# A change to a kernel

A Trainium2 kernel in raw Bass. Each change is traced through the code before it is run; then its result is given, and at the end why.

## The inputs

From the reference program:

~~~python
kernel_name = 'mk_conv_preact_d1_conv_nchw64_r2_933e22'
~~~

The reference program's inputs, by name, type and shape:

~~~text
x: float32 [4, 32, 128, 128]
L0_conv_qw: float32 [32, 32, 3, 3]
L0_conv_qb: float32 [32]
L0_conv_kw: float32 [32, 32, 3, 3]
L0_conv_kb: float32 [32]
L0_conv_vw: float32 [32, 32, 3, 3]
L0_conv_vb: float32 [32]
L0_conv_gq: float32 [128]
L0_conv_bq: float32 [128]
L0_conv_gk: float32 [128]
L0_conv_bk: float32 [128]
L0_conv_gv: float32 [128]
L0_conv_bv: float32 [128]
L0_conv_bias_table: float32 [225, 8]
L0_conv_proj_w: float32 [128, 128]
L0_conv_proj_b: float32 [128]
L0_conv_c1w: float32 [32, 32, 3, 3]
L0_conv_c1b: float32 [32]
L0_conv_c2w: float32 [32, 32, 3, 3]
L0_conv_c2b: float32 [32]
~~~

## The kernel

This version passes the check below. Parts that the changes do not touch are left out, as marked.

~~~python
from contextlib import ExitStack
import numpy as np
import concourse.bass as bass
from concourse import mybir
F32 = mybir.dt.float32
F16 = mybir.dt.float16
BF16 = mybir.dt.bfloat16
ALU = mybir.AluOpType
ACT = mybir.ActivationFunctionType
AX = mybir.AxisListType
RMAX = bass.bass_isa.ReduceOp.max
P = 128
B, C, IMG = 4, 32, 128
WIN = 16
TS = WIN // 2
TOK = TS * TS
E = 4 * C
HEADS = 8
HD = E // HEADS
HP = HEADS // 2
NROW = IMG // WIN
NWIN = IMG // WIN
PAIRS = NROW * NWIN // 2
G = IMG // 2
NT = G * G
HROWS = WIN + 2
HWIN = HROWS * TS
QKV = 3 * E
VW = 2 * HD + 1
GN_EPS = 1e-5
LN_EPS = 1e-5
SCALE = (C // HEADS) ** -0.5
XN_UP = 64.0
W_TOP = 16.0
QK_TOP = 8192.0
F16_TOP = 60000.0
LN_BOUND = float(E) ** 0.5
GN_BOUND = float(IMG)
GQ, BQ, GK, BK, GV, BV, PB, C1B, EVEN, ODD, C2B = range(11)
NVEC = 11
# ... lines 41 to 44 left out
NXF = 4
def conv_attention(nc, x_al, x_sh, wqkv, bqkv, bias_t, proj_t, vecs, w1, w2, ident, sel_mean, sel_ones, out):
    with ExitStack() as ctx:
        def sb(name, shape, dt=F32):
            return ctx.enter_context(nc.sbuf_tensor(name, shape, dt))
        def psum(name, shape, dt=F32):
            return ctx.enter_context(nc.psum_tensor(name, shape, dt))
        def sem(name):
            return ctx.enter_context(nc.semaphore(name))
        y_ps = [psum(f"y_ps{i}", [P, 512]) for i in range(2)]
        t_ps = psum("t_ps", [P, 2, 2, P])
        s_ps = psum("s_ps", [P, 2, 512])
        pt_ps = psum("pt_ps", [P, HP, P])
        o_ps = psum("o_ps", [P, HP, 2, VW])
        ox_ps = psum("ox_ps", [P, 512])
        vec = sb("vec", [P, NVEC])
        idf = sb("idf", [P, P])
        selm = sb("selm", [P, P])
        ones_f = sb("ones_f", [P, P])
# ... lines 64 to 69 left out
        b_tmp = sb("b_tmp", [P, QKV], BF16)
        biasS = sb("biasS", [P, 2, HP * TOK])
        projw = sb("projw", [P, P])
        projg = sb("projg", [P, P])
# ... lines 74 to 95 left out
        qk_aff = sb("qk_aff", [P, 4])
        s_inv = sb("s_inv", [P, 1])
        neg_half = sb("neg_half", [P, 4])
        pbias = sb("pbias", [P, 1])
# ... lines 100 to 103 left out
        gmv = sb("gmv", [P, 2])
        xn_aff = sb("xn_aff", [P, 2])
        gm = sb("gm", [P, 8])
        xr = sb("xr", [P, G, G])
# ... lines 108 to 126 left out
        v_bd = [sb(f"v_bd{i}", [P, HP, 2, VW]) for i in range(8)]
        sc = [sb(f"sc{i}", [P, HP, 2, TOK]) for i in range(4)]
        mx = [sb(f"mx{i}", [P, HP, 2]) for i in range(2)]
        pt = [sb(f"pt{i}", [P, HP, P]) for i in range(2)]
        rs = [sb(f"rs{i}", [P, HP, 2]) for i in range(2)]
        on = [sb(f"on{i}", [P, 2, HP, HD]) for i in range(2)]
        qk_t = [sb(f"qk_t{i}", [P, 2, 2 * P]) for i in range(2)]
        q_hi = [sb(f"q_hi{i}", [P, 4, 2, TOK], F16) for i in range(2)]
# ... lines 135 to 181 left out
        qk_hi_done = sem("qk_hi_done")
        qk_split = sem("qk_split")
        scores_done = sem("scores_done")
        biased = sem("biased")
        maxed = sem("maxed")
        shifted = sem("shifted")
        exped = sem("exped")
        ptr_done = sem("ptr_done")
        pt_copied = sem("pt_copied")
        pv_done = sem("pv_done")
        sums_inv = sem("sums_inv")
        normed = sem("normed")
        ot_done = sem("ot_done")
        ot_copied = sem("ot_copied")
        proj_done = sem("proj_done")
        xr_added = sem("xr_added")
        c1_done = sem("c1_done")
        gelu_done = sem("gelu_done")
        h_border = sem("h_border")
        c2_done = sem("c2_done")
        xf_loaded = [sem(f"xf_loaded{i}") for i in range(NXF)]
        res_added = sem("res_added")
        ln_pow = sem("ln_pow")
        h_rows = sem("h_rows")
        h_raw = sem("h_raw")
        scores_bank = sem("scores_bank")
        y_ready = sem("y_ready")
        stored = [sem(f"stored{i}") for i in range(NXF)]
        RES0 = 1
        FIRST, BODY, BODIES = 4, 8, 2
        HEAD = range(-4, 0)
        EPILOGUE = range(FIRST + BODY * BODIES, PAIRS + 4)
        head_pair = [hp for bank in range(2) for hp in range(bank, HP, 2)]
        c_ps = [y_ps[0][:, :], y_ps[1][:, :], s_ps[:, 0, :], s_ps[:, 1, :]]
        def head(b, step, tile=None, tile_first=False):
            for i in HEAD:
                if tile is not None and tile_first:
                    tile(b - 1, T2N - len(HEAD) + HEAD.index(i))
                step(i, b * PAIRS, b * (PAIRS // 2), b * NROW, b * (NROW // 2), 0)
                if tile is not None and not tile_first:
                    tile(b - 1, T2N - len(HEAD) + HEAD.index(i))
        def steps(e, b, step, followed):
            for i in range(FIRST):
                step(i, b * PAIRS, b * (PAIRS // 2), b * NROW, b * (NROW // 2), 0, b, followed)
            with e.Fori(0, BODIES) as t:
                for i in range(FIRST, FIRST + BODY):
                    step(i, b * PAIRS + t * BODY, b * (PAIRS // 2) + t * (BODY // 2), b * NROW + t * (BODY // 4),
                         b * (NROW // 2) + t * (BODY // 8), t * (BODY // 4), b, followed)
            for i in EPILOGUE:
                step(i, b * PAIRS, b * (PAIRS // 2), b * NROW, b * (NROW // 2), 0, b, followed)
        def inner(a):
            return slice(1, TS) if a == 0 else slice(0, TS - 1) if a == 3 else slice(0, TS)
        def at_offset(t, a):
            return t[:, a, :].rearrange("p (w i j) -> p w i j", w=NWIN, i=TS)[:, :, inner(a), :]
        def rows_under(t, a):
            g = t[:, :, :].rearrange("p w (i z j) -> p w i z j", z=2, j=TS)
            return g[:, :, a // 2 + inner(a).start:a // 2 + inner(a).stop, a % 2, :]
        def by_head(y):
            return y.rearrange("p (y h x) -> p h y x", y=2, h=HEADS)
# ... lines 241 to 248 left out
        def images(e, image):
            with e.Fori(0, B - 1) as b:
                image(b, True)
            image(B - 1, False)
        def has(n):
            return 0 <= n < PAIRS
        block = ctx.enter_context(nc.Block())
        @block.sync
        def _(sp):
            def load(dst, src, done):
                sp.dma_start(dst[tuple(slice(None) for _ in dst.shape)], src).then_inc(done, 16)
            for dst, src in ((vec, vecs), (wst, wqkv), (bst, bqkv), (ones_f, sel_ones)):
                load(dst, src, loaded_qkv)
            def row(b, r):
                if r >= 2:
                    sp.wait_ge(xn_done, b * NROW + r)
                else:
                    sp.wait_ge(xn_done, b * NROW + 1)
                sp.dma_start(xs[r % 2][:, :, :], x_sh[b, :, r, :].rearrange("p (w t) -> p w t", w=NWIN)).then_inc(
                    loaded_xs[r % 2], 16)
            def reload(b, t):
                sp.wait_ge(stored[t % NXF], (b * (T2N // NXF) + t // NXF + 1) * 16)
                sp.dma_start(xf[t % NXF][:, :], x_al[b, :, 512 * t:512 * (t + 1)]).then_inc(xf_loaded[t % NXF], 16)
            def image(b, followed):
                for r in range(4, NROW):
                    row(b, r)
                if followed:
# ... lines 276 to 279 left out
                for t in range(NXF):
                    reload(b, t)
                if followed:
                    row(b + 1, 2)
                    row(b + 1, 3)
                for t in range(T2N):
                    sp.wait_ge(y_ready, b * T2N + (t + 1) + 1)
                    sp.dma_start(out[b, :, 512 * t:512 * (t + 1)], xf[t % NXF][:, :]).then_inc(stored[t % NXF], 16)
                    if 1 <= t < T2N - NXF + 1:
                        reload(b, t + NXF - 1)
            sp.dma_start(xst[:, :], x_al[0]).then_inc(loaded_xst, 16)
            for dst, src in ((selm, sel_mean), (projw, proj_t), (w1s, w1), (w2s, w2), (idf, ident),
                             (biasS, bias_t)):
                load(dst, src, loaded_consts)
            for r in range(4):
                row(0, r)
            images(sp, image)
            for i in range(NXF):
                sp.wait_ge(stored[i], 16 * B * T2N // NXF + 16)
        @block.vector
        def _(v):
            n = [0]
            def link(ins):
                n[0] += 1
                ins.then_inc(setup_dve, 1)
                v.wait_ge(setup_dve, n[0])
            v.memset(neg_half[:, :], -0.5).then_inc(xr_begun, 1)
            v.memset(wait_slot[:, :], 0.0).then_inc(xn_done, 1)
            v.memset(s_inv[:, :], 0.0).then_inc(res_added, RES0)
            v.memset(pbias[:, :], 0.0).then_inc(y_ready, 1)
            v.memset(up[:, :], 0.0).then_inc(stored[0], 16)
            v.memset(gm[:, :], 0.0).then_inc(stored[1], 16)
            v.memset(w_up[:, :], 0.0).then_inc(stored[2], 16)
            v.memset(y_up[:, :], 0.0).then_inc(stored[3], 16)
            v.wait_ge(loaded_qkv, 16 * 4)
            for t in range(3):
                v.tensor_reduce(amax[:, t:t + 1], wst[:, :, E * t:E * (t + 1)], AX.XY, ALU.max,
                                apply_absolute_value=True)
            v.tensor_reduce(amax[:, A_VEC:A_PROJ], vec[:, 0:C1B + 1].unsqueeze(2), AX.X, ALU.max,
                            apply_absolute_value=True).then_inc(amax_done, 1)
            v.tensor_copy(ones_b[:, :], ones_f[:, :])
            v.wait_ge(setup_pool, 1)
            link(v.tensor_scalar(sw[:, :], amax_all[:, 0:3], 1e-15, None, ALU.max))
            link(v.reciprocal(cw[:, :], sw[:, :]))
            v.tensor_scalar(sw[:, :], cw[:, :], W_TOP, None, ALU.mult).then_inc(w_scaled, 1)
            v.wait_ge(w_scaled, 1)
            link(v.tensor_scalar(cw[:, :], sw[:, :], XN_UP, None, ALU.mult))
            for t in range(3):
                cols = slice(E * t, E * (t + 1))
                v.tensor_scalar(bst[:, cols], bst[:, cols], cw[:, t:t + 1], None, ALU.mult).then_inc(bias_scaled, 1)
            link(v.tensor_tensor(eps_y[:, :], cw[:, :], cw[:, :], ALU.mult))
            def low_weights():
                for t in range(3):
                    cols = slice(E * t, E * (t + 1))
                    v.wait_ge(w_hi_done, t + 1)
                    v.scalar_tensor_tensor(w_lo[:, :, cols], wst[:, :, cols], sw[:, t:t + 1], w_hi[:, :, cols],
                                           ALU.mult, ALU.subtract).then_inc(weights_ready, 1)
            def qk_scales():
                gb = amax_all[:, A_VEC:A_VEC + 4].rearrange("p (j k) -> p j k", k=2)
                v.tensor_scalar(cqk[:, 0:2], gb[:, :, 0], LN_BOUND, 1e-15, ALU.mult, ALU.max)
                link(v.tensor_scalar(eps_y[:, :], eps_y[:, :], LN_EPS, None, ALU.mult))
                link(v.tensor_tensor(cqk[:, 2:4], cqk[:, 0:2], gb[:, :, 1], ALU.add))
                link(v.reciprocal(cqk[:, 0:2], cqk[:, 2:4]))
                v.tensor_tensor(s_inv[:, :], cqk[:, 2:3], cqk[:, 3:4], ALU.mult)
                link(v.tensor_scalar(cqk[:, 0:2], cqk[:, 0:2], QK_TOP, None, ALU.mult))
                v.tensor_scalar(s_inv[:, :], s_inv[:, :], SCALE / (QK_TOP * QK_TOP), None, ALU.mult)
                for j in range(2):
                    v.tensor_scalar(qk_aff[:, 2 * j:2 * j + 2], vec[:, 2 * j:2 * j + 2], cqk[:, j:j + 1], None, ALU.mult)
            def largest():
                v.wait_ge(loaded_consts, 16 * 6)
                v.tensor_reduce(amax[:, A_PROJ:A_PROJ + 1], projw[:, :], AX.X, ALU.max, apply_absolute_value=True)
                v.tensor_reduce(amax[:, A_C1:A_C1 + 1], w1s[:, :, :], AX.XY, ALU.max, apply_absolute_value=True)
                v.tensor_reduce(amax[:, A_C2:A_C2 + 1], w2s[:, :, :], AX.XY, ALU.max, apply_absolute_value=True).then_inc(
                    amax_done, 1)
            def conv_scales():
                v.wait_ge(setup_pool, 2)
                a_vec = lambda k: amax_all[:, A_VEC + k:A_VEC + k + 1]
                v.tensor_scalar(wtop[:, :], amax_all[:, A_C1:A_C2 + 1], 1e-15, None, ALU.max)
                link(v.scalar_tensor_tensor(vb[:, 0:1], a_vec(GV), LN_BOUND, a_vec(BV), ALU.mult, ALU.add))
                v.reciprocal(w_up[:, :], wtop[:, :])
                link(v.scalar_tensor_tensor(vb[:, 1:2], amax_all[:, A_PROJ:A_PROJ + 1], float(E), vb[:, 0:1],
                                            ALU.mult, ALU.mult))
                v.tensor_scalar(w_up[:, :], w_up[:, :], W_TOP, None, ALU.mult)
                link(v.scalar_tensor_tensor(bound[:, 0:1], vb[:, 1:2], GN_BOUND, a_vec(PB), ALU.add, ALU.add))
                link(v.tensor_scalar(bound[:, 1:2], bound[:, 0:1], wtop[:, 0:1], 9.0 * C, ALU.mult, ALU.mult))
                link(v.tensor_scalar(bound[:, 1:2], bound[:, 1:2], a_vec(C1B), 1e-10, ALU.add, ALU.max))
                link(v.reciprocal(up[:, :], bound[:, :]))
                link(v.tensor_scalar(up[:, :], up[:, :], F16_TOP, None, ALU.mult))
# ... lines 368 to 371 left out
                v.wait_ge(setup_pe, 1)
                v.tensor_scalar(pbias[:, :], pt_ps[:, 0, 0:1], vec[:, PB:PB + 1], up[:, 0:1], ALU.add, ALU.mult)
                v.tensor_tensor(c2_scale[:, :], y_down[:, 1:2], up[:, 0:1], ALU.mult).then_inc(c_scales, 1)
                v.wait_ge(c_scales, 1)
            def low_conv_weights():
                for j, (w, hi, lo) in enumerate(((w1s, w1_hi, w1_lo), (w2s, w2_hi, w2_lo))):
                    v.wait_ge(c_hi_done, j + 1)
                    v.scalar_tensor_tensor(lo[:, :, :], w[:, :, :], w_up[:, j:j + 1], hi[:, :, :], ALU.mult,
                                           ALU.subtract).then_inc(c_scaled, 1)
            def stats(b, j):
                if j == 0:
                    v.wait_ge(loaded_xst, 16 * b + 16)
                ins = v.bn_stats(gst[:, j, :], xst[:, 512 * j:512 * (j + 1)])
                if j == 7:
                    ins.then_inc(gn_chain, 1)
            def moments(b):
                v.wait_ge(gn_chain, b * 7 + 1)
                v.tensor_copy(wait_slot[:, :], vec[:, 0:1])
                v.bn_aggr(gmv[:, :], gst[:, :, :]).then_inc(gn_dve, 1)
            def scales(b, meanwhile=None):
                v.wait_ge(gn_pe, b * 2 + 1)
                v.tensor_copy(gm[:, 0:1], ox_ps[:, 0:1]).then_inc(gn_chain, 1)
                v.wait_ge(gn_chain, b * 7 + 2)
                v.tensor_tensor(gm[:, 1:2], gmv[:, 0:1], gm[:, 0:1], ALU.subtract).then_inc(gn_chain, 1)
                v.wait_ge(gn_chain, b * 7 + 3)
                v.scalar_tensor_tensor(gm[:, 2:3], gm[:, 1:2], gm[:, 1:2], gmv[:, 1:2], ALU.mult, ALU.add).then_inc(
                    gn_dve, 1)
                v.wait_ge(gn_pe, b * 2 + 2)
                v.tensor_scalar(gm[:, 3:4], ox_ps[:, 0:1], GN_EPS, None, ALU.add).then_inc(gn_dve, 1)
                if meanwhile is not None:
                    meanwhile()
                v.wait_ge(gn_pool, b + 1)
                v.tensor_scalar(xn_aff[:, 0:1], gm[:, 4:5], XN_UP, None, ALU.mult).then_inc(gn_chain, 1)
                v.wait_ge(gn_chain, b * 7 + 4)
                v.scalar_tensor_tensor(xn_aff[:, 1:2], gm[:, 0:1], -1.0, xn_aff[:, 0:1], ALU.mult, ALU.mult).then_inc(
                    xn_scales, 1)
            def start_scales(b):
                v.tensor_tensor(gm[:, 7:8], gm[:, 4:5], up[:, 0:1], ALU.mult).then_inc(gn_chain, 1)
                v.wait_ge(gn_chain, b * 7 + 5)
                v.tensor_tensor(gm[:, 5:6], gm[:, 0:1], gm[:, 7:8], ALU.mult).then_inc(gn_chain, 1)
                v.wait_ge(gn_chain, b * 7 + 6)
                v.tensor_tensor(gm[:, 6:7], pbias[:, :], gm[:, 5:6], ALU.subtract).then_inc(gn_chain, 1)
                v.wait_ge(gn_chain, b * 7 + 7)
            def row(r, r0):
                v.wait_ge(xn_raw, r0 + (r + 1))
                t = xnf[r % 2][:, :, :].rearrange("p w (i j) -> p w i j", j=TS)
                v.memset(t[0:C, :, 1:HROWS - 1, 0:1], 0.0)
                v.memset(t[3 * C:4 * C, :, 1:HROWS - 1, TS - 1:TS], 0.0).then_inc(xn_done, 1)
            def low(b, t):
                rows = slice(T1R * t, T1R * (t + 1))
                v.wait_ge(gelu_done, b * T1N + (t + 1))
                v.tensor_scalar(h_hi[:, rows, :], hst[t % 6][:, :, :], up[:, 1:2], None, ALU.mult).then_inc(
                    h_hi_done, 1)
                v.wait_ge(h_hi_done, b * T1N + (t + 1))
                v.scalar_tensor_tensor(h_lo[:, rows, :], hst[t % 6][:, :, :], up[:, 1:2], h_hi[:, rows, :],
                                       ALU.mult, ALU.subtract).then_inc(h_split, 1)
            def last_part(r, p0, r0, first=False):
                v.wait_ge(xhi_done, (r0 + r) * 4 + 4)
                if not first:
                    v.wait_ge(conv_done, p0 + (4 * r - 4))
                v.tensor_tensor(at_offset(x_lo[r % 2], 3), rows_under(xnf[r % 2], 3), at_offset(x_hi[r % 2], 3),
                                ALU.subtract).then_inc(xlo_last, 1)
# ... lines 434 to 446 left out
                        ins = v.memset(h[32 * q:32 * q + 32, rows, out_of:out_of + 1], 0.0)
                ins.then_inc(h_border, 1)
            def low_qk(i, h0):
                if has(i + 1):
                    h = (i + 1) // 2
                    v.wait_ge(qk_hi_done, h0 + (h + 1))
                    for par in range(2):
                        v.scalar_tensor_tensor(q_lo[h % 2][:, :, par, :],
                                               qk_t[h % 2][:, 0, :].rearrange("p (w t) -> p w t", w=4),
                                               vec[:, EVEN + par:EVEN + par + 1], q_hi[h % 2][:, :, par, :],
                                               ALU.mult, ALU.subtract)
                    v.tensor_tensor(k_lo[h % 2][:, :], qk_t[h % 2][:, 1, :], k_hi[h % 2][:, :],
                                    ALU.subtract).then_inc(qk_split, 1)
            def step(i, p0, h0, r0, rr0, row0, b=None, followed=False):
                if has(i + 4):
                    m = i + 4
                    v.wait_ge(conv_done, p0 + (m + 1))
                    if m >= 2:
                        v.wait_ge(ln_scales, p0 + (m - 1))
                    for t in range(3):
                        ins = v.bn_stats(ln_st[m % 2][:, t, :], y_ps[m % 2][:, E * t:E * (t + 1)])
                    ins.then_inc(ln_stats, 1)
                    v.wait_ge(ln_stats, p0 + (m + 1))
                    v.tensor_copy(wait_slot[:, :], vec[:, 0:1])
                    for t in range(3):
                        ins = v.bn_aggr(ln_mv[m % 2][:, t, :], ln_st[m % 2][:, t, :])
                    ins.then_inc(ln_moments, 1)
                if i % 4 == 3:
                    low_qk(i, h0)
                if i % 4 == 3 and i >= 7:
                    r = (i - 7) // 4
                    v.wait_ge(proj_done, r0 + (r + 1))
                    if i == 7:
                        v.wait_ge(xr_begun, b * 4 + 5)
                    rows = xr[:, bass.ds((row0 + r) * TS, TS), :].rearrange("p i (w j) -> p w i j", w=NWIN)
                    v.tensor_tensor(rows, rows, ox_ps[:, :].rearrange("p (w i j) -> p w i j", w=NWIN, i=TS),
                                    ALU.add).then_inc(xr_added, 1)
                if has(i):
                    v.wait_ge(scores_done, p0 + (i + 1))
                    if i >= 4:
                        v.wait_ge(ptr_done, p0 + (i - 3))
                    v.scalar_tensor_tensor(sc[i % 4][:, :, :, :].rearrange("p (a h) w k -> p a (h w k)", a=2),
                                           s_ps[:, :, 0:256], s_inv[:, 0:1], biasS[:, :, :],
                                           ALU.mult, ALU.add).then_inc(biased, 1)
                    v.wait_ge(biased, p0 + (i + 1))
                    if i >= 2:
                        v.wait_ge(shifted, p0 + (i - 1))
                    v.tensor_reduce(mx[i % 2][:, :, :], sc[i % 4][:, :, :, :], AX.X, ALU.max).then_inc(maxed, 1)
                if i % 4 == 1:
                    low_qk(i, h0)
                if i % 4 == 3 and 2 <= (i + 9) // 4 < NROW:
                    row((i + 9) // 4, r0)
                if has(i - 2):
                    m = i - 2
                    v.wait_ge(pv_done, p0 + (m + 1))
                    v.reciprocal(rs[m % 2][:, :, :], o_ps[:, :, :, VW - 1]).then_inc(sums_inv, 1)
                    v.wait_ge(sums_inv, p0 + (m + 1))
                    if m >= 2:
                        v.wait_ge(ot_done, p0 + (m - 1))
                    for par in range(2):
                        q = slice(64 * par, 64 * par + 64)
                        ins = v.tensor_tensor(
                            on[m % 2][q, :, :, :],
                            o_ps[q, :, :, HD * par:HD * (par + 1)].rearrange("p h w d -> p w h d"),
                            rs[m % 2][q, :, :].rearrange("p h w -> p w h").unsqueeze(3).to_broadcast(
                                [64, 2, HP, HD]),
                            ALU.mult)
                    ins.then_inc(normed, 1)
                if i % 2 == 0 and has(i + 2):
                    h = (i + 2) // 2
                    v.wait_ge(qkt_done, h0 + (h + 1))
                    if h >= 2:
                        v.wait_ge(scores_done, p0 + (2 * h - 2))
                    for par in range(2):
                        v.tensor_scalar(q_hi[h % 2][:, :, par, :],
                                        qk_t[h % 2][:, 0, :].rearrange("p (w t) -> p w t", w=4),
                                        vec[:, EVEN + par:EVEN + par + 1], None, ALU.mult)
                    v.tensor_copy(k_hi[h % 2][:, :], qk_t[h % 2][:, 1, :]).then_inc(qk_hi_done, 1)
                if i % 4 == 2 and 2 <= (i + 8) // 4 < NROW:
                    last_part((i + 8) // 4, p0, r0)
                if i >= PAIRS - 4 and followed:
                    stats(b + 1, i - (PAIRS - 4))
                for t in low_in.get(i, ()):
                    low(b, t)
            def result(b, t):
                v.wait_ge(c2_done, b * T2N + (t + 1))
                v.scalar_tensor_tensor(yt[t % 2][:, :], c2_bank[t], c2_scale[:, 0:1],
                                       xr[:, T2R * t:T2R * (t + 1), :].rearrange("p i j -> p (i j)"),
                                       ALU.mult, ALU.add).then_inc(res_added, 1)
                v.wait_ge(res_added, b * T2N + (t + 1) + RES0)
                v.wait_ge(xf_biased, b * T2N + (t + 1))
                v.scalar_tensor_tensor(xf[t % NXF][:, :], yt[t % 2][:, :], x_down[:, 0:1], xf[t % NXF][:, :],
                                       ALU.mult, ALU.add).then_inc(y_ready, 1)
            def image(b, followed):
                steps(v, b, step, followed)
# ... lines 542 to 545 left out
                if followed:
                    scales(b + 1)
                    start_scales(b + 1)
                    row(0, (b + 1) * NROW)
                    row(1, (b + 1) * NROW)
                for t in range(BORDER1, T1N):
                    low(b, t)
                border(b, T1N, 2)
                for t in range(T2N - len(HEAD)):
                    if followed and t % 2 == 0:
                        last_part(t // 2, (b + 1) * PAIRS, (b + 1) * NROW)
                    result(b, t)
                if followed:
# ... lines 559 to 578 left out
        def _(pool):
# ... lines 580 to 600 left out
            def bias_link(ins):
                n[0] += 1
                ins.then_inc(bias_split, 1)
                pool.wait_ge(bias_split, n[0])
# ... lines 605 to 608 left out
            def begin(b, first):
                pool.wait_ge(gn_dve, b * 3 + 3)
                pool.tensor_tensor(gm[:, 4:5], gm[:, 3:4], neg_half[:, 0:1], ALU.pow).then_inc(gn_pool, 1)
                if first:
                    pool.wait_ge(amax_done, 2)
                    pool.partition_all_reduce(amax_all[:, A_PROJ:A_C2 + 1], amax[:, A_PROJ:A_C2 + 1], P, RMAX).then_inc(
                        setup_pool, 1)
                for r in range(2):
                    for a in range(3):
                        part(r, a, b * PAIRS, b * NROW, first)
            def part(r, a, p0, r0, first=False):
                pool.wait_ge(xhi_done, (r0 + r) * 4 + a + 1)
                if r >= 2 or not first:
                    pool.wait_ge(conv_done, p0 + (4 * r - 4))
                pool.tensor_tensor(at_offset(x_lo[r % 2], a), rows_under(xnf[r % 2], a),
                                   at_offset(x_hi[r % 2], a), ALU.subtract).then_inc(xlo_done, 1)
            def split(b, r):
                pool.wait_ge(xr_hi_done, b * NROW + (r + 1))
                rows = slice(TS * r + 1, TS * (r + 1) + 1)
                pool.tensor_tensor(xr_lo[:, rows, 1:G + 1], xr[:, TS * r:TS * (r + 1), :], xr_hi[:, rows, 1:G + 1],
                                   ALU.subtract).then_inc(xr_split, 1)
            def step(i, p0, h0, r0, rr0, row0, b=None, followed=False):
                if has(i + 4):
                    m = i + 4
                    j = m % 2
                    pool.wait_ge(ln_moments, p0 + (m + 1))
                    if m >= 2:
                        pool.wait_ge(ln_v, p0 + (m - 1))
                    pool.tensor_tensor(ln_ve[j][:, :], ln_mv[j][:, :, 1], eps_y[:, :], ALU.add)
                    pool.tensor_scalar(ln_nm[j][:, :], ln_mv[j][:, :, 0], -1.0, None, ALU.mult).then_inc(
                        ln_var_eps, 1)
                    pool.wait_ge(ln_var_eps, p0 + (m + 1))
                    pool.tensor_tensor(ln_rs[j][:, :], ln_ve[j][:, :], neg_half[:, 0:3], ALU.pow).then_inc(
                        ln_pow, 1)
                    pool.wait_ge(ln_pow, p0 + (m + 1))
                    pool.tensor_tensor(ln_nr[j][:, :], ln_nm[j][:, :], ln_rs[j][:, :], ALU.mult).then_inc(
                        ln_scales, 1)
                if has(i):
                    pool.wait_ge(maxed, p0 + (i + 1))
                    pool.tensor_tensor(sc[i % 4][:, :, :, :], sc[i % 4][:, :, :, :],
                                       mx[i % 2][:, :, :].unsqueeze(3).to_broadcast([P, HP, 2, TOK]),
                                       ALU.subtract).then_inc(shifted, 1)
                if i % 4 < 3 and 2 <= (i + 8) // 4 < NROW:
                    part((i + 8) // 4, i % 4, p0, r0)
                for r in split_in.get(i, ()):
                    split(b, r)
            def image(b, followed):
                steps(pool, b, step, followed)
                split(b, NROW - 1)
                if followed:
                    begin(b + 1, False)
                    head(b + 1, step)
# ... lines 661 to 664 left out
        def _(act):
            act.wait_ge(w_scaled, 1)
            for t in range(3):
                cols = slice(E * t, E * (t + 1))
                act.activation(w_hi[:, :, cols], wst[:, :, cols], ACT.Identity, scale=sw[:, t:t + 1]).then_inc(
                    w_hi_done, 1)
            act.wait_ge(zeroed, 2)
            def row(r, r0, rr0, first=False):
                act.wait_ge(loaded_xs[r % 2], (rr0 + (r // 2 + 1)) * 16)
                if not first:
                    act.wait_ge(xlo_done, (r0 + (r - 1)) * 3)
                    act.wait_ge(xlo_last, r0 + (r - 1))
                act.activation(xnf[r % 2][:, :, :], xs[r % 2][:, :, :], ACT.Identity, scale=xn_aff[:, 0:1],
                               bias=xn_aff[:, 1:2]).then_inc(xn_raw, 1)
            def part(r, a, p0, r0, first=False):
                act.wait_ge(xn_done, r0 + (r + 1) + 1)
                if r >= 2 or not first:
                    act.wait_ge(conv_done, p0 + (4 * r - 4))
                act.activation(at_offset(x_hi[r % 2], a), rows_under(xnf[r % 2], a), ACT.Copy).then_inc(
                    xhi_done, 1)
            def gelu(b, t, src, **scaled):
                act.activation(hst[t % 6][:, :, :], src, ACT.Gelu, **scaled).then_inc(gelu_done, 1)
            def c1_tile(t):
                return c1_bank[t][:, 0:T1R * (G + 1)].rearrange("p (i j) -> p i j", i=T1R)
            def c1_out(b, t):
                act.wait_ge(c1_done, b * T1N + (t + 1))
                if t >= 6:
                    act.wait_ge(h_split, b * T1N + (t - 5))
                gelu(b, t, c1_tile(t), scale=y_down[:, 0:1], bias=vec[:, C1B:C1B + 1])
            def split(b, r):
                act.wait_ge(xr_added, b * NROW + (r + 1))
                act.activation(xr_hi[:, TS * r + 1:TS * (r + 1) + 1, 1:G + 1], xr[:, TS * r:TS * (r + 1), :],
                               ACT.Copy).then_inc(xr_hi_done, 1)
            def start_xr(k):
                act.activation(xr[:, G // 4 * k:G // 4 * (k + 1), :].rearrange("p i j -> p (i j)"),
                               xst[:, NT // 4 * k:NT // 4 * (k + 1)],
                               ACT.Identity, scale=gm[:, 7:8], bias=gm[:, 6:7]).then_inc(xr_begun, 1)
            def step(i, p0, h0, r0, rr0, row0, b=None, followed=False):
                if i % 4 == 3 and 2 <= (i + 9) // 4 < NROW:
                    row((i + 9) // 4, r0, rr0)
                if 2 <= (i + 8) // 4 < NROW:
                    for a in parts_of[i % 4]:
                        part((i + 8) // 4, a, p0, r0)
                if i % 2 == 0 and has(i + 2):
                    h = (i + 2) // 2
                    act.wait_ge(tr_done, p0 + (2 * h + 2))
                    if h >= 2:
                        act.wait_ge(qk_split, h0 + (h - 1))
                    for t in range(2):
                        ins = act.activation(qk_t[h % 2][:, t, :], t_ps[:, t, :, :].rearrange("p a n -> p (a n)"),
                                             ACT.Identity, scale=qk_aff[:, 2 * t:2 * t + 1],
                                             bias=qk_aff[:, 2 * t + 1:2 * t + 2])
                    ins.then_inc(qkt_done, 1)
                if has(i - 1):
                    m = i - 1
                    act.wait_ge(ptr_done, p0 + (m + 1))
                    if m >= 2:
                        act.wait_ge(pv_done, p0 + (m - 1))
                    act.activation(pt[m % 2][:, :, :], pt_ps[:, :, :], ACT.Copy).then_inc(pt_copied, 1)
                if i % 4 == 2 and i >= 6:
                    r = (i - 6) // 4
                    act.wait_ge(ot_done, p0 + (4 * r + 4))
                    if r >= 2:
                        act.wait_ge(proj_done, r0 + (r - 1))
                    for w in range(2):
                        for par in range(2):
                            ins = act.activation(
                                ot[r % 2][64 * par:64 * par + 64, :].rearrange("p (m w t) -> p m w t", w=2, t=TOK)[:, :, w, :],
                                ox_ps[64 * w:64 * w + 64, :].rearrange("p (m a t) -> p m a t", a=2, t=TOK)[:, :, par, :],
                                ACT.Copy)
                    ins.then_inc(ot_copied, 1)
                if has(i + 4):
                    m = i + 4
                    j = m % 2
# ... lines 739 to 755 left out
                    ins.then_inc(ln_v, 1)
                if has(i):
                    act.wait_ge(shifted, p0 + (i + 1))
                    act.activation(sc[i % 4][:, :, :, :], sc[i % 4][:, :, :, :], ACT.Exp).then_inc(exped, 1)
                if i == PAIRS + 3:
                    split(b, NROW - 1)
                for t in c1_in.get(i, ()):
                    if t < RAW1:
# ... lines 764 to 777 left out
            def bias(b, t):
                act.wait_ge(xf_loaded[t % NXF], (b * (T2N // NXF) + (t // NXF + 1)) * 16)
                act.activation(xf[t % NXF][:, :], xf[t % NXF][:, :], ACT.Identity, bias=vec[:, C2B:C2B + 1]).then_inc(
                    xf_biased, 1)
            def bias_and_start(b, t):
                bias(b, t)
                k = t - 5
                if 0 <= k < 3:
                    act.wait_ge(res_added, b * T2N + 2 * (k + 1) + RES0)
                    start_xr(k)
            def image(b, followed):
# ... lines 789 to 791 left out
                if followed:
                    act.wait_ge(xn_scales, b + 2)
                    for r in range(2):
                        row(r, (b + 1) * NROW, (b + 1) * (NROW // 2))
                for r in range(2):
                    if followed:
                        for a in range(4):
                            part(r, a, (b + 1) * PAIRS, (b + 1) * NROW)
                    for t in (2 * r, 2 * r + 1):
                        bias(b, t)
# ... lines 802 to 819 left out
            images(act, image)
        @block.tensor
        def _(pe):
            pe.wait_ge(loaded_consts, 16 * 6)
            pe.matmul(pt_ps[:, 0, 0:1], projw[:, :], vec[:, BV:BV + 1], start=True, stop=True).then_inc(setup_pe, 1)
            def mean_of_phases(b, n, of):
                pe.wait_ge(gn_dve, b * 3 + n)
                pe.matmul(ox_ps[:, 0:1], selm[:, :], of, start=True, stop=True).then_inc(gn_pe, 1)
            def c1(b, t):
                if t == 0:
                    pe.wait_ge(c_scaled, 2)
                pe.wait_ge(xr_split, b * NROW + min((T1R * (t + 1) - 1) // TS, NROW - 1) + 1)
                if t < 2:
                    pe.wait_ge(ln_v, b * PAIRS + PAIRS - 1 + t)
                elif t < RAW1:
                    pe.wait_ge(h_raw, b * RAW1 + (t - 1))
                elif t < 6:
                    pe.wait_ge(biased, b * PAIRS + PAIRS)
                elif t < 8:
                    pe.wait_ge(h_raw, b * RAW1 + (t - 3))
                else:
                    pe.wait_ge(gelu_done, b * T1N + (t - 3))
                for a in range(4):
                    ay, ax = a // 2, a % 2
                    for n, (ww, xx) in enumerate(((w1_hi, xr_hi), (w1_hi, xr_lo), (w1_lo, xr_hi))):
                        ins = pe.matmul(c1_bank[t][:, 0:T1R * (G + 1)], ww[:, a, :],
                                        xx[:, T1R * t + ay:T1R * (t + 1) + ay, ax:ax + G + 1],
                                        start=(a == 0 and n == 0), stop=(a == 3 and n == 2))
                ins.then_inc(c1_done, 1)
            def step(i, p0, h0, r0, rr0, row0, b=None, followed=False):
                if has(i + 4):
                    m = i + 4
                    r, s = m // 4, m % 4
                    if s == 0:
                        pe.wait_ge(xlo_done, (r0 + (r + 1)) * 3)
                        pe.wait_ge(xlo_last, r0 + (r + 1))
                    if m >= 2:
                        pe.wait_ge(ln_v, p0 + (m - 1))
                    y = y_ps[m % 2][:, 0:QKV]
                    pe.matmul(y, ones_b[0:96, :], b_parts[0:96, :], start=True, stop=False)
                    for a in range(4):
                        cols = {0: slice(0, E // 2), 3: slice(E // 2, E)}.get(a, slice(0, E))
                        for xx, ww in ((x_hi, w_hi), (x_hi, w_lo), (x_lo, w_hi)):
                            ins = pe.matmul(y.rearrange("p (t e) -> p t e", t=3)[:, :, cols],
                                            xx[r % 2][:, a, P * s:P * (s + 1)],
                                            ww[:, a, :].rearrange("p (t e) -> p t e", t=3)[:, :, cols],
                                            start=False, stop=(a == 3 and xx is x_lo))
                    ins.then_inc(conv_done, 1)
                if i < PAIRS + 3:
                    for t in c1_in.get(i, ()):
                        c1(b, t)
                if has(i + 3):
                    m = i + 3
                    pe.wait_ge(ln_qk, p0 + (m + 1))
                    if m % 2 == 0 and m >= 2:
                        pe.wait_ge(qkt_done, h0 + m // 2)
                    for t in range(2):
                        ins = pe.transpose(t_ps[:, t, m % 2, :], qk_n[m % 2][:, t, :], idf[:, :])
                    ins.then_inc(tr_done, 1)
                if i % 4 == 3 and i >= 7:
                    r = (i - 7) // 4
                    pe.wait_ge(ot_copied, r0 + (r + 1))
                    pe.matmul(ox_ps[:, :], projg[:, :], ot[r % 2][:, :], start=True, stop=True).then_inc(
                        proj_done, 1)
                if i == PAIRS + 3:
                    for t in c1_in[i]:
                        c1(b, t)
                if has(i):
                    h = i // 2
                    pe.wait_ge(qk_split, h0 + (h + 1))
                    if i == 0:
                        pe.wait_ge(res_added, b * T2N + RES0)
                    if i >= 1:
                        pe.wait_ge(biased, p0 + i)
                    for hp in range(HP):
                        rows = slice(32 * hp, 32 * hp + 32)
                        if hp >= 2:
                            pe.wait_ge(scores_bank, (p0 + i) * 2 + (hp - 1))
                        for w in range(2):
                            tok = slice(P * (i % 2) + TOK * w, P * (i % 2) + TOK * (w + 1))
                            c0 = (hp // 2) * 128 + TOK * w
                            for n, (qq, kk) in enumerate(((q_hi, k_hi), (q_hi, k_lo), (q_lo, k_hi))):
                                ins = pe.matmul(s_ps[:, hp % 2, c0:c0 + TOK], qq[h % 2][rows, 2 * (i % 2) + w, :, :].rearrange("p a t -> p (a t)"),
                                                kk[h % 2][rows, tok], start=(n == 0), stop=(n == 2))
                        if hp < 2:
                            ins.then_inc(scores_bank, 1)
                    ins.then_inc(scores_done, 1)
                if has(i - 1):
                    m = i - 1
                    pe.wait_ge(exped, p0 + (m + 1))
                    if m >= 1:
                        pe.wait_ge(pt_copied, p0 + m)
                    for g in range(HP):
                        ins = pe.transpose(pt_ps[:, g, :], sc[m % 4][:, g, :, :].rearrange("p w k -> p (w k)"),
                                           idf[:, :])
                    ins.then_inc(ptr_done, 1)
                if has(i - 2):
                    m = i - 2
                    pe.wait_ge(pt_copied, p0 + (m + 1))
                    if m >= 1:
                        pe.wait_ge(normed, p0 + m)
                    for g in range(HP):
                        ins = pe.matmul(o_ps[:, g, :, :].rearrange("p w d -> p (w d)"), pt[m % 2][:, g, :],
                                        v_bd[m % 8][:, g, :, :].rearrange("p w d -> p (w d)"),
                                        start=True, stop=True)
                    ins.then_inc(pv_done, 1)
                if has(i - 3):
                    m = i - 3
                    pe.wait_ge(normed, p0 + (m + 1))
                    if m % 4 == 0 and m >= 4:
                        pe.wait_ge(xr_added, r0 + m // 4)
                    pe.transpose(ox_ps[:, P * (m % 4):P * (m % 4 + 1)], on[m % 2][:, :, :, :].rearrange(
                        "p w h d -> p (w h d)"), idf[:, :]).then_inc(ot_done, 1)
            def c2(b, t):
                if t == 0:
                    pe.wait_ge(h_border, b * 2 + 1)
                if T2R * (t + 1) + 1 > T1R * BORDER1:
                    pe.wait_ge(h_border, b * 2 + 2)
                if 1 <= t < 4:
                    pe.wait_ge(gelu_done, b * T1N + (10 + t))
                elif t >= 4:
                    pe.wait_ge(res_added, b * T2N + (3, 4, 5, 6)[t - 4] + RES0)
                for a in range(4):
                    ay, ax = a // 2, a % 2
                    for n, (ww, hh) in enumerate(((w2_hi, h_hi), (w2_hi, h_lo), (w2_lo, h_hi))):
                        ins = pe.matmul(c2_bank[t], ww[:, a, :],
                                        hh[:, T2R * t + ay:T2R * (t + 1) + ay, ax:ax + G],
                                        start=(a == 0 and n == 0), stop=(a == 3 and n == 2))
                ins.then_inc(c2_done, 1)
            def image(b, followed):
                steps(pe, b, step, followed)
                c1(b, 11)
                if followed:
                    mean_of_phases(b + 1, 1, gmv[:, 0:1])
                c1(b, 12)
                if followed:
                    mean_of_phases(b + 1, 2, gm[:, 2:3])
                for t in range(T2N - len(HEAD)):
                    c2(b, t)
                if followed:
                    pe.wait_ge(res_added, b * T2N + 2 + RES0)
                    head(b + 1, step, c2)
# ... lines 962 to 972 left out
def _phases(n):
    p = np.arange(P)
    return p // (2 * C), p // C % 2, p % C
def _group_weights(w, e_out, shift):
    py, px, ci = _phases(P)
    oy, ox, co = e_out
    wp = np.zeros((P, 4, len(co)), w.dtype)
    for a in range(4):
        ky = (2 * (a // 2) + shift[0] * py[:, None] + shift[1] * oy[None, :] + shift[2]) + 0 * co[None, :]
        kx = (2 * (a % 2) + shift[0] * px[:, None] + shift[1] * ox[None, :] + shift[2]) + 0 * co[None, :]
        ok = (ky >= 0) & (ky < 3) & (kx >= 0) & (kx < 3)
        k, m = np.nonzero(ok)
        wp[k, a, m] = w[co[m], ci[k], ky[k, m], kx[k, m]]
    return wp
def _row_weights(w, e_out):
    col, ci = np.divmod(np.arange(P), C)
    oy, ox, co = e_out
    wp = np.zeros((P, 4, len(co)), w.dtype)
    for a in range(4):
        ky = a - oy[None, :] + 0 * ci[:, None]
        kx = col[:, None] - ox[None, :]
        k, m = np.nonzero((ky >= 0) & (ky < 3) & (kx >= 0) & (kx < 3))
        wp[k, a, m] = w[co[m], ci[k], ky[k, m], kx[k, m]]
    return wp
def kernel(**inputs):
    import concourse.bacc as _bacc
    from concourse.bass_utils import run_bass_kernel_spmd as _run
    arrays, outputs = _lay_out(inputs)
    nc = _bacc.Bacc("TRN2", target_bir_lowering=False, num_devices=1)
    args = {n: nc.dram_tensor(f"in_{n}_dram", a.shape, mybir.dt.from_np(a.dtype), kind="ExternalInput").ap()
            for n, a in arrays.items()}
    out = nc.dram_tensor("out_0_dram", (B, P, NT), F32, kind="ExternalOutput").ap()
    conv_attention(nc, out=out, **args)
    r = _run(nc, [{f"in_{n}_dram": a for n, a in arrays.items()}], core_ids=[0])
    y = r.results[0]["out_0_dram"].reshape(B, 2, 2, C, G, G)
    return np.ascontiguousarray(y.transpose(0, 3, 4, 1, 5, 2)).reshape(B, C, IMG, IMG)
def _lay_out(inputs):
# ... lines 1010 to 1012 left out
    x_al = np.ascontiguousarray(xp).reshape(B, P, NT)
    win = np.zeros((B, C, NROW, NWIN, HROWS, HROWS), x.dtype)
    win[..., 1:-1, 1:-1] = x.reshape(B, C, NROW, WIN, NWIN, WIN).transpose(0, 1, 2, 4, 3, 5)
    x_sh = np.stack([win[..., c:c + 2 * TS:2] for c in range(4)], axis=1).reshape(B, P, NROW, NWIN * HWIN)
    e = np.arange(E)
    order = [hp for bank in range(2) for hp in range(bank, HP, 2)]
    hd, py, c4, px = np.unravel_index(e, (HEADS, 2, HD // 4, 2))
    f_nat = (hd * (HD // 4) + c4) * 4 + py * 2 + px
    py, hd, c4, px = np.unravel_index(e, (2, HEADS, HD // 4, 2))
# ... lines 1022 to 1051 left out
~~~

## The check

Each version is built for the chip and then run in the instruction-level simulator with its race detector on. The run must end, and the outputs must be finite and agree with the reference within bounds. A version can fail by a data race, a semaphore race, a deadlock, NaN or inf, wrong values, a read of memory that it has not written, or a refusal by the build. The simulator fills memory that was never written with NaN and refuses most reads of bytes that still belong to an earlier tile.

## Change 1, to the kernel above

~~~diff
--- before.py
+++ after.py
@@ -473,6 +473,13 @@
                     ins.then_inc(ln_moments, 1)
                 if i % 4 == 3:
                     low_qk(i, h0)
+                if has(i):
+                    v.wait_ge(scores_done, p0 + (i + 1))
+                    if i >= 4:
+                        v.wait_ge(ptr_done, p0 + (i - 3))
+                    v.scalar_tensor_tensor(sc[i % 4][:, :, :, :].rearrange("p (a h) w k -> p a (h w k)", a=2),
+                                           s_ps[:, :, 0:256], s_inv[:, 0:1], biasS[:, :, :],
+                                           ALU.mult, ALU.add).then_inc(biased, 1)
                 if i % 4 == 3 and i >= 7:
                     r = (i - 7) // 4
                     v.wait_ge(proj_done, r0 + (r + 1))
@@ -482,12 +489,6 @@
                     v.tensor_tensor(rows, rows, ox_ps[:, :].rearrange("p (w i j) -> p w i j", w=NWIN, i=TS),
                                     ALU.add).then_inc(xr_added, 1)
                 if has(i):
-                    v.wait_ge(scores_done, p0 + (i + 1))
-                    if i >= 4:
-                        v.wait_ge(ptr_done, p0 + (i - 3))
-                    v.scalar_tensor_tensor(sc[i % 4][:, :, :, :].rearrange("p (a h) w k -> p a (h w k)", a=2),
-                                           s_ps[:, :, 0:256], s_inv[:, 0:1], biasS[:, :, :],
-                                           ALU.mult, ALU.add).then_inc(biased, 1)
                     v.wait_ge(biased, p0 + (i + 1))
                     if i >= 2:
                         v.wait_ge(shifted, p0 + (i - 1))
@@ -846,6 +847,13 @@
                                         xx[:, T1R * t + ay:T1R * (t + 1) + ay, ax:ax + G + 1],
                                         start=(a == 0 and n == 0), stop=(a == 3 and n == 2))
                 ins.then_inc(c1_done, 1)
+            def by_feature(m, p0, r0):
+                if has(m):
+                    pe.wait_ge(normed, p0 + (m + 1))
+                    if m % 4 == 0 and m >= 4:
+                        pe.wait_ge(xr_added, r0 + m // 4)
+                    pe.transpose(ox_ps[:, P * (m % 4):P * (m % 4 + 1)], on[m % 2][:, :, :, :].rearrange(
+                        "p w h d -> p (w h d)"), idf[:, :]).then_inc(ot_done, 1)
             def step(i, p0, h0, r0, rr0, row0, b=None, followed=False):
                 if has(i + 4):
                     m = i + 4
@@ -876,6 +884,8 @@
                     for t in range(2):
                         ins = pe.transpose(t_ps[:, t, m % 2, :], qk_n[m % 2][:, t, :], idf[:, :])
                     ins.then_inc(tr_done, 1)
+                if i % 4 == 0:
+                    by_feature(i - 4, p0, r0)
                 if i % 4 == 3 and i >= 7:
                     r = (i - 7) // 4
                     pe.wait_ge(ot_copied, r0 + (r + 1))
@@ -923,13 +933,8 @@
                                         v_bd[m % 8][:, g, :, :].rearrange("p w d -> p (w d)"),
                                         start=True, stop=True)
                     ins.then_inc(pv_done, 1)
-                if has(i - 3):
-                    m = i - 3
-                    pe.wait_ge(normed, p0 + (m + 1))
-                    if m % 4 == 0 and m >= 4:
-                        pe.wait_ge(xr_added, r0 + m // 4)
-                    pe.transpose(ox_ps[:, P * (m % 4):P * (m % 4 + 1)], on[m % 2][:, :, :, :].rearrange(
-                        "p w h d -> p (w h d)"), idf[:, :]).then_inc(ot_done, 1)
+                if i % 4 != 3:
+                    by_feature(i - 3, p0, r0)
             def c2(b, t):
                 if t == 0:
                     pe.wait_ge(h_border, b * 2 + 1)
~~~

### Trace

1. Hunks in order.
 - Vector `step`: the block that reads `s_ps`, writes `sc[i % 4]` and increments `biased` moves ahead of the `xr` addition, which reads all of `ox_ps`. Its waits on `scores_done` and `ptr_done` move with it.
 - Second Vector hunk: the old copy goes; the `biased` wait and `tensor_reduce` stay.
 - PE: `by_feature(m, p0, r0)` is defined. It transposes `on[m % 2]` into `ox_ps` and increments `ot_done`.
 - PE `step`: `if i % 4 == 0: by_feature(i - 4, p0, r0)` is added before the projection.
 - PE end of step: the transpose now runs only for `i % 4 != 3`.

2. Is every pair transposed once and in order? PAIRS = 32. Pair 0 moves from step 3 to step 4, followed there by pair 1 at the end. Steps 5 and 6 take pairs 2 and 3, step 7 none, step 8 pairs 4 and 5. Last: step 32 takes 28 and 29, step 34 takes 31. `ot_done` counts 32 per image, in order.

3. Does the moved Vector block deadlock at step 7? It waits for `scores_done` of pair 7. PE issues projection 0 first, which needs `ot_copied`, which comes from `ot_done` >= 4 (pair 3, end of step 6). The scores then wait for `qk_split` and `biased` >= 7. `low_qk` still precedes the moved block on Vector, and `biased` 7 is from Vector step 6. Neither needs `xr_added`, so Vector advances to the addition.

4. Does the delayed transpose starve `normed`? At Vector step 4, m = 2 waits `ot_done` >= 1, which is pair 0, issued early in PE step 4 with `normed` >= 1 from Vector step 2. At step 8, m = 6 waits `ot_done` >= 5, pair 4; PE needs `xr_added` >= 1 from Vector step 7. No cycle. `on` reuse stays behind `ot_done`.

5. Is the early affine safe on its buffers? `sc[i % 4]` is guarded by `ptr_done` >= i-3, moved along. `s_ps` is guarded by `scores_done`. The reduction still waits for `biased`. That move closes.

6. The guard inside `by_feature` is `if m % 4 == 0 and m >= 4`, tested on the Python m. The loop is `e.Fori(0, BODIES)` over i = 4..11, with t only entering offsets such as p0 and r0, not i. Formerly the in-loop values m = i-3 were 1..8, so m = 4 and m = 8 both emitted the wait, and pair 0 was outside at i = 3. Now i = 4 gives m = 0 inside the loop, and no `xr_added` wait is emitted on either trip.

7. Trip t = 0: pair 0, no earlier projection in this image. Trip t = 1: p0 has grown by 8, so i = 4 handles real pair 8. Projection 1 ran at i = 11 of trip 0 and filled `ox_ps[:, :]`. Vector's addition reads it at real step 11 and makes `xr_added` r0+2. The former wait for exactly that count, at i = 11 with m = 8, is gone. The write is to `ox_ps[:, 0:128]`, the same bank.

8. Could another wait order it? For real step 12, PE passes:
 - `conv` of pair 16: `ln_v` of pair 14, `xlo_done` and `xlo_last` for row 4, all dependent at most on Vector step 10.
 - `ln_qk` of pair 15: part of the ACT body is left out, but its scales come from `ln_moments` 15, which Vector issues in step 11 before the addition.
 - `normed` >= 9: Vector step 10.
 - In step 11 the scores need `biased` of pair 10, and `pv` of pair 9 needs `normed` of pair 8; both are step 10.
 None covers the addition. The printed `row((i + 9) // 4, r0)` on Vector follows the addition, but it prepares row 5, which conv 16 does not need.

9. Does `proj_done` help? It orders projection before addition only, not addition before the next write. The move in step 3 makes the addition later still, behind `scores_done` of pair 11. TensorE and VectorE are separate streams, and the Trainium skill's PSUM page calls for a semaphore guard per bank and quadrant.

10. Other rows: i = 8 has m = 4, waiting r0+1, and on trip 1 that is r0+3 for real pair 12. Epilogue i = 20 has m = 16 and waits r0+4. Only pair 8 of each image is bare. `c1_in` is left out; the finding rests on the printed waits.

11. Weighing: counts balance and no cycle appears. The unguarded PE write to `ox_ps` at i = 4, trip 1, against Vector's read in the `xr` addition is unordered on every schedule, so the race detector should report it before wrong values matter.

Verdict before the run: it fails with a data race (chance of passing: 6 in 100).

### Result

The version failed with a data race.

~~~text
PsumBankConflict: PSUM bank conflict (core 0): PE WRITE(ox_ps) and the earlier DVE READ(ox_ps) both use PSUM bank 7, partitions 0-31, and nothing orders them: the earlier instruction is DVE instruction #294 and engine PE is only synchronized with DVE instructions through #289.
Prior Instruction I-891 : DVE TensorTensor out=[dt.float32@xr_set:R[DVE_tmp_900][[4096, 128], [8, 8], [64, 8], [1, 8]]] in=[dt.float32@xr_set:R[DVE_tmp_900][[4096, 128], [8, 8], [64, 8], [1, 8]], dt.float32@ox_ps_set:[[512, 128], [1, 512]]] op=AluOpType.add  update:S[xr_added]++1
Current Instruction I-5090 :  PE Matmult wait:S[normed]>=R[PE_tmp_5087] out=[dt.float32@ox_ps_set:[[512, 128], [1, 128]]] in=[dt.float32@idf_set:[[128, 128], [1, 128]], dt.float32@on0_set:[[128, 128], [1, 128]]] start_tensor_calc=True stop_tensor_calc=True is_transpose=True tile_size=(128, 128) tile_position=(0, 0)  update:S[ot_done]++1
~~~

## Trying a fix

Steps 6 and 7 found it: I-5090, the `ot_done` transpose on `normed`, meets I-891, DVE's `xr_added` addition, in `ox_ps` bank 7. PE knows DVE through #289, not #294. A repair must cover the second trip; waiting at `i == 11` avoids a first-image count of zero.

~~~diff
--- before.py
+++ after.py
@@ -936,4 +936,6 @@
                 if i % 4 != 3:
                     by_feature(i - 3, p0, r0)
+                elif i == FIRST + BODY - 1:
+                    pe.wait_ge(xr_added, r0 + (i - 3) // 4)
             def c2(b, t):
                 if t == 0:
~~~

At `i == 11` the wait asks for `r0 + 2`, the addition of that same step, so PE's next `ox_ps` transpose follows it on both trips. Vector reaches the addition with only scores and projection already issued by PE, so no cycle appears. The transposes stay where the change put them. What remains is a second conflict hidden behind the first, perhaps around left-out ACT lines; the printed waits show none. Chance of passing: 90 in 100.

The patched version passed the check.

The run confirms that the wait at `i == 11` orders pair 8's transpose; the patched version was not run on a chip. The fault is cured with more order than needed. PE's step 12 convolution waits for the addition too, as it did before the change, and trip 1's wait repeats the one at `i = 20`, `m = 16`. A wait beside the transpose would leave that convolution free of the addition. "only scores and projection already issued by PE" is false: Vector also needs `conv_done` of pair 15 (a count of 16) and `ptr_done` of pair 7 (a count of 8). PE issues both before the new wait, so there is still no cycle.

## Why change 1 failed

A guard tested in Python is settled once for each emitted copy of a loop body, whatever the trip. Before the change the copy at i = 11 carried the wait for r0 + 2 at its end, and the next trip's code stood behind it in PE's stream.

A chip could be harmed: the Trainium skill's PSUM page states that a TensorE write and a VectorE access in one bank and quadrant at the same time raise an error, and that colliding reads mostly return wrong data. The transpose could also overwrite projected values not yet added.

The trace in hindsight. The trace reached the real cause. Step 6 decided it, by separating the Python m from the real pair number, and step 7 placed the overlap at pair 8 on trip 1. Both hold.

Step 8 relied on a partly left-out ACT body for `ln_qk`, and step 10 noted that `c1_in` is not printed. The message settles both doubts: counted back from the addition at #294, the affine is #293, `low_qk` is #290 to #292 and the last `bn_aggr` of pair 15 is likely #289, where PE's knowledge ends. The moves examined in steps 3 to 5 remain in the patched version, which passed.

To carry over. When a statement moves to another step of a body that a hardware loop repeats, re-evaluate each Python guard with the new in-loop index, then ask for every trip whether the real index still needs the wait. Where the first trip needs none, that Python test cannot tell the trips apart; a wait at the end of the body, for a count that each trip reaches, also protects the start of the next one.
